# A change to a kernel

A Trainium2 kernel in Tile. Each change is traced through the code before it is run; then its result is given, and at the end why.

## The inputs

The reference program's inputs, by name, type and shape:

~~~text
x: float32 [8, 256, 256]
ctx_1024: float32 [8, 256, 256]
L0_attn_Wq: float32 [6, 256, 256]
L0_attn_bq: float32 [6, 256]
L0_attn_Wk: float32 [6, 256, 256]
L0_attn_bk: float32 [6, 256]
L0_attn_Wv: float32 [6, 256, 256]
L0_attn_bv: float32 [6, 256]
L0_attn_Wo: float32 [6, 256, 256]
L0_attn_bo: float32 [6, 256]
L0_attn_g1: float32 [6, 256]
L0_attn_be1: float32 [6, 256]
L0_attn_W1: float32 [6, 256, 1024]
L0_attn_b1: float32 [6, 1024]
L0_attn_W2: float32 [6, 1024, 256]
L0_attn_b2: float32 [6, 256]
L0_attn_g2: float32 [6, 256]
L0_attn_be2: float32 [6, 256]
L0_attn_gf: float32 [256]
L0_attn_bf: float32 [256]
L0_xattn_wq1: float32 [16, 16, 16]
L0_xattn_wk1: float32 [16, 16, 16]
L0_xattn_wq2: float32 [16, 16, 16]
L0_xattn_wk2: float32 [16, 16, 16]
L0_xattn_wv: float32 [16, 16, 16]
L0_xattn_wo: float32 [256, 256]
L0_xattn_gain: float32 []
L0_ffn_cn_w1: float32 [256, 256]
L0_ffn_cn_b1: float32 [256]
L0_ffn_cn_w2: float32 [256, 128]
L0_ffn_cn_b2: float32 [128]
L0_ffn_cn_w3: float32 [128, 64]
L0_ffn_cn_b3: float32 [64]
L0_ffn_cn_w4: float32 [64, 1]
L0_ffn_cn_b4: float32 [1]
L0_ffn_gc_w1: float32 [256, 128]
L0_ffn_gc_b1: float32 [128]
L0_ffn_gc_w2: float32 [128, 64]
L0_ffn_gc_b2: float32 [64]
L0_ffn_gc_w3: float32 [64, 1]
L0_ffn_gc_b3: float32 [1]
L0_ffn_adaptive_range: float32 [1]
~~~

## The kernel

This version passes the check below.

~~~python
import heapq
from contextlib import ExitStack
import concourse.bass as bass
import concourse.tile as tile
from concourse import mybir
from concourse.masks import make_identity
from concourse._compat import with_exitstack
F32 = mybir.dt.float32
F32R = mybir.dt.float32r
BF16 = mybir.dt.bfloat16
I32 = mybir.dt.int32
AF = mybir.ActivationFunctionType
ALU = mybir.AluOpType
AX = mybir.AxisListType
PSUM = bass.MemoryType.PSUM
DRAM = bass.MemoryType.DRAM
NB = 8
NLAY = 6
P = 128
TABLE = True
ORD = True
F_Q = 0.125
WB = 4
WR = 4
LAG = 1
HHB = 3
GROUPS = ((0, 1, 2, 3, 4, 5, 6, 7),)
G = 1 / 16
T_S = 11 * G
T_W = 24.5 * G
T_F = 34 * G
Q_T = (2 * G, 3 * G, 4 * G, 5 * G, 6 * G, 7 * G, 7.6 * G, 8.2 * G, 8.8 * G)
S_T = (0.0, 2 * G, 5.5 * G, 4 * G, 7.5 * G)
S_E = 0.9 * G
S_F = (10.5 * G, 11.1 * G, G)
U_O = (1.5, 2.0, 2.4)
U_B0 = 10.0
UH = 7.4
U_P2 = 30.0
U_SET = 49.0
U_DMA = (11.0, 14.0, 1.0)
U_XO = 6.0
U_FF = 9.5
U_SLOW = 4
SD = 8
U_DT = 0.5
P_L = 1.35
X_O = (8.0, 16.0, 18.5)
U_V = 26.0
FFP = 3.1
F_O = (1.45, 2.0, 2.85, 7.6, 11.4, 14.5)
W_T = (3 * G, 4.5 * G, 5.5 * G, 8 * G)
F_P = 0.16
W_P = 1
M_W = 1
M_F = 1
M_V = 0
M_L = 11
TAIL = True
W_A = (0.03, 0.06)
T_U = (0.8, 1.0)
T_FF = 1.0
NOW = [0.0]
T_UU = 49.0
T_END = 50.7
def run_tasks(tasks):
    heap = [(t0, n, t0, ln, mk, None) for n, (t0, ln, mk) in enumerate(tasks)]
    heapq.heapify(heap)
    while heap:
        t, n, t0, ln, mk, g = heapq.heappop(heap)
        NOW[0] = t
        if g is None:
            g = mk()
            if g is None:
                continue
        try:
            f = next(g)
        except StopIteration:
            continue
        heapq.heappush(heap, (t0 + ln * f, n, t0, ln, mk, g))
@with_exitstack
def decoder_kernel(ctx: ExitStack, tc: tile.TileContext, A, out, nlay=NLAY, groups=GROUPS):
    nc = tc.nc
    pe, act, dve, pool, sp = nc.tensor, nc.scalar, nc.vector, nc.gpsimd, nc.sync
    cpool = ctx.enter_context(tc.tile_pool(name="const", bufs=1))
    sbp = ctx.enter_context(tc.tile_pool(name="sb", bufs=1))
    psp = ctx.enter_context(tc.tile_pool(name="ps", bufs=1, space=PSUM))
    drp = ctx.enter_context(tc.tile_pool(name="dr", bufs=1, space=DRAM))
    def C(name, shape, dt=F32):
        return cpool.tile(list(shape), dt, name=name)
    def S(tag, shape, dt=F32, bufs=1):
        return sbp.tile(list(shape), dt, tag=tag, name=tag, bufs=bufs)
    def T2(tag, bufs, dt=F32):
        return S(tag, [P, 2, 256], dt, bufs)
    PSB = {"q": 4, "h": 2, "o": 1, "av": 1}
    def PS(tag="q"):
        return psp.tile([P, 2, 256], F32, tag=tag, name="p_" + tag, bufs=PSB[tag])
    def half(t):
        return slice(t * P, (t + 1) * P)
    last_op = {}
    def follow(key, ins):
        if key in last_op:
            tc.add_manual_dep(ins.ins, last_op[key].name,
                              mybir.DependencyInfo(mybir.DependencyClass.NoSync, mybir.DependencyReason.DATA), reason="order")
        last_op[key] = ins.ins
    def table_op(ins):
        if TABLE:
            follow("table", ins)
    def mm(o, **kw):
        ins = pe.matmul(o, **kw)
        if ORD:
            follow("pe", ins)
    def tp(*a):
        ins = pe.transpose(*a)
        if ORD:
            follow("pe", ins)
    def mm3(o, w, x, start=True, stop=True, late="x"):
        order = [[(wh, xh) for (wh, wl), (xh, xl) in zip(w, x)],
                 [(wl, xh) if late == "x" else (wh, xl) for (wh, wl), (xh, xl) in zip(w, x)],
                 [(wh, xl) if late == "x" else (wl, xh) for (wh, wl), (xh, xl) in zip(w, x)]]
        order = sum(order, [])
        for i, (l, r) in enumerate(order):
            mm(o, lhsT=l, rhs=r, start=start and i == 0, stop=stop and i == len(order) - 1)
    xr = [C(f"xr{b}", [P, 2, 256]) for b in range(NB)]
    x_in = A["x"].rearrange("b (t p) d -> b p t d", p=P)
    out_v = out.rearrange("b (t p) d -> b p t d", p=P)
    sp.dma_start(out=xr[groups[0][0]], in_=x_in[groups[0][0]])
    ident = C("ident", [P, P])
    make_identity(nc, ident)
    maskT = C("maskT", [P, P])
    pool.memset(maskT, 1.0)
    pool.affine_select(maskT, maskT, [[-1, P]], ALU.is_ge, 0.0, base=0, channel_multiplier=1)
    maskT4 = maskT.unsqueeze(1).to_broadcast([P, 4, P])
    eo = C("eo", [P, 2])
    dve.tensor_reduce(eo, ident.rearrange("p (g e d) -> p e g d", e=2, d=16), AX.XY, ALU.add)
    epc = C("epc", [P, 1])
    dve.tensor_reduce(epc, ident.rearrange("p (c r) -> p c r", r=32)[:, :, 16:17], AX.XY, ALU.add)
    dve.tensor_scalar(epc, epc, 1e-6, None, ALU.mult)
    npass = nlay * len(groups)
    W = {}
    raws = {}
    def wload(kind, w, j=0):
        if w >= npass:
            return
        l = w % nlay
        r = T2("wraw", WR)
        if kind in "qkvo":
            sp.dma_start(out=r, in_=A["L0_attn_W" + kind][l].rearrange("(k p) n -> p k n", p=P))
        elif kind == "1":
            sp.dma_start(out=r, in_=A["L0_attn_W1"][l].rearrange("(k p) (j n) -> j p k n", p=P, n=256)[j])
        else:
            sp.dma_start(out=r, in_=A["L0_attn_W2"][l].rearrange("(j k p) n -> j p k n", p=P, k=2)[j])
        raws[kind, w, j] = r
    seq = [("q", 0), ("k", 0), ("v", 0), ("o", 0), ("1", 0)]
    for j in range(1, 4):
        seq += [("1", j), ("2", j - 1)]
    seq += [("2", 3)]
    nload = [0]
    def wnext(n):
        for _ in range(n):
            if nload[0] < npass * len(seq):
                kind, j = seq[nload[0] % len(seq)]
                wload(kind, nload[0] // len(seq), j)
                nload[0] += 1
    def wprep(kind, w, j=0):
        if w >= npass:
            return
        i = w * len(seq) + seq.index((kind, j))
        if i > 0:
            wnext(i + WR - nload[0])
        r = raws.pop((kind, w, j))
        tag = {"1": "w1", "2": "w2"}.get(kind, "wa")
        h = T2(tag + "h", WB, F32R)
        lo = T2(tag + "l", WB, F32R)
        dve.tensor_copy(h, r)
        (dve if w else pool).tensor_tensor(lo, r, h, ALU.subtract)
        W[kind, w, j] = (h, lo)
    bqk1 = C("bqk1", [P, 2, NLAY, 2])
    one = C("one", [P, 1])
    dve.memset(one, 1.0)
    mhalf = C("mhalf", [P, 2])
    dve.memset(mhalf, -0.5)
    bcol = C("bcol", [P, 72])
    rowd = drp.tile([18, 256], F32, name="rowd")
    def prep_biases():
        qkraw = T2("hf", 3).rearrange("p a b -> p (a b)")[0:24, 0:P]
        sp.dma_start(out=qkraw[0:12], in_=A["L0_attn_bq"].rearrange("l (c p) -> (l c) p", p=P))
        sp.dma_start(out=qkraw[12:24], in_=A["L0_attn_bk"].rearrange("l (c p) -> (l c) p", p=P))
        pt = PS()
        tp(pt[:, 0, 0:24], qkraw, ident[0:24, 0:24])
        dve.tensor_scalar(bqk1.rearrange("p a l c -> p (a l c)"), pt[:, 0, 0:24], 1.0, None, ALU.add)
        craw = T2("hf", 3).rearrange("p a b -> p (a b)")[0:72, 0:P]
        sp.dma_start(out=craw[0:48], in_=A["L0_attn_b1"].rearrange("l (c p) -> (l c) p", p=P))
        sp.dma_start(out=craw[48:60], in_=A["L0_attn_b2"].rearrange("l (c p) -> (l c) p", p=P))
        sp.dma_start(out=craw[60:72], in_=A["L0_attn_bo"].rearrange("l (c p) -> (l c) p", p=P))
        pt = PS()
        tp(pt[:, 0, 0:72], craw, ident[0:72, 0:72])
        dve.tensor_copy(bcol[:, 0:48], pt[:, 0, 0:48])
        dve.tensor_scalar(bcol[:, 48:72], pt[:, 0, 48:72], -1.0, None, ALU.mult)
        ra = T2("hf", 3)[0:18, 0, :]
        rb = T2("hf", 3)[0:18, 0, :]
        pool.memset(rb, 0.0)
        sp.dma_start(out=ra[0:6], in_=A["L0_attn_bv"])
        sp.dma_start(out=ra[6:12], in_=A["L0_attn_bo"])
        sp.dma_start(out=ra[12:18], in_=A["L0_attn_b2"])
        sp.dma_start(out=rb[7:12], in_=A["L0_attn_be2"][0:5])
        sp.dma_start(out=rb[12:18], in_=A["L0_attn_be1"])
        dve.tensor_tensor(ra, ra, rb, ALU.add)
        sp.dma_start(out=rowd, in_=ra)
    gb = {}
    def rload(which, w):
        if w < npass:
            t = S("row" + which, [P, 256], bufs=1)
            sp.dma_start(out=t, in_=rowd[6 * "vof".index(which) + w % nlay].unsqueeze(0).to_broadcast([P, 256]))
            gb[which, w] = t.unsqueeze(1).to_broadcast([P, 2, 256])
    def gload(which, w):
        if w < npass:
            l = w % nlay
            t = S("gb" + which, [P, 256], bufs=1)
            sp.dma_start(out=t, in_=A["L0_attn_g" + which][l].unsqueeze(0).to_broadcast([P, 256]))
            gb[which, w] = t.unsqueeze(1).to_broadcast([P, 2, 256])
    def b1col(l, f):
        return bcol[:, l * 8 + f:l * 8 + f + 1]
    def b2col(l, c):
        return bcol[:, 48 + l * 2 + c:49 + l * 2 + c]
    def bocol(l, c):
        return bcol[:, 60 + l * 2 + c:61 + l * 2 + c]
    def rstd_of(var, n, eng=None):
        e = eng or dve
        v = S("nv", [P, 32], bufs=2)[:, 0:n]
        if n == 2:
            z = S("nz", [P, 32], bufs=3)[:, 0:n]
            pool.tensor_scalar(v, var, 1e-5, 1.0, ALU.add, ALU.mult)
            pool.tensor_tensor(z, v, mhalf, ALU.pow)
            return z
        t = S("nt", [P, 32], bufs=2)[:, 0:n]
        z = S("nz", [P, 32], bufs=3)[:, 0:n]
        dve.tensor_scalar(v, var, 1e-5, None, ALU.add)
        dve.tensor_scalar(t.bitcast(I32), v.bitcast(I32), 1, None, ALU.logical_shift_right)
        dve.tensor_scalar(z.bitcast(I32), t.bitcast(I32), -1, 0x5F3759DF, ALU.mult, ALU.add)
        for _ in range(3):
            e.tensor_tensor(t, z, z, ALU.mult)
            if e is dve:
                e.scalar_tensor_tensor(t, t, -0.5, v, ALU.mult, ALU.mult)
                e.scalar_tensor_tensor(z, t, 1.5, z, ALU.add, ALU.mult)
            else:
                e.tensor_tensor(t, t, v, ALU.mult)
                e.tensor_scalar(t, t, -0.5, 1.5, ALU.mult, ALU.add)
                e.tensor_tensor(z, z, t, ALU.mult)
        return z
    def moments(y):
        st = S("bst", [P, 2, 6], bufs=2)
        mv = S("bmv", [P, 2, 2], bufs=2)
        for t in range(2):
            dve.bn_stats(st[:, t, :], y[:, t, :])
        for t in range(2):
            dve.bn_aggr(mv[:, t, :], st[:, t, :])
        return mv
    def normalize(y):
        mv = moments(y)
        z = rstd_of(mv[:, :, 1], 2)
        for t in range(2):
            dve.tensor_scalar(y[:, t, :], y[:, t, :], mv[:, t, 0:1], z[:, t:t + 1], ALU.subtract, ALU.mult)
    def normalize2(y, t0, step, eng=pool):
        mv = moments(y)
        z = rstd_of(mv[:, :, 1], 2, eng)
        nb = S("nb", [P, 2], bufs=2)
        eng.tensor_scalar(nb, mv[:, :, 0], -1.0, None, ALU.mult)
        eng.tensor_tensor(nb, nb, z, ALU.mult)
        yield t0 + step
        for t in range(2):
            act.activation(y[:, t, :], y[:, t, :], AF.Identity, scale=z[:, t:t + 1], bias=nb[:, t:t + 1])
    def affine(y, g, r, mode, t0):
        if mode == 1:
            mv = moments(y)
            for t in range(2):
                dve.scalar_tensor_tensor(y[:, t, :], y[:, t, :], mv[:, t, 0:1], g[:, t, :], ALU.subtract, ALU.mult)
            z = rstd_of(mv[:, :, 1], 2)
            for t in range(2):
                if r is None:
                    dve.tensor_scalar(y[:, t, :], y[:, t, :], z[:, t:t + 1], None, ALU.mult)
                else:
                    dve.scalar_tensor_tensor(y[:, t, :], y[:, t, :], z[:, t:t + 1], r[:, t, :], ALU.mult, ALU.add)
            yield t0
            return
        if mode == 2:
            mv = moments(y)
            z = rstd_of(mv[:, :, 1], 2)
            nb = S("nb", [P, 2], bufs=2)
            dve.scalar_tensor_tensor(nb, mv[:, :, 0], -1.0, z, ALU.mult, ALU.mult)
            yield t0
            for t in range(2):
                act.activation(y[:, t, :], y[:, t, :], AF.Identity, scale=z[:, t:t + 1], bias=nb[:, t:t + 1])
        else:
            normalize(y)
            yield t0
        pool.tensor_tensor(y, y, g, ALU.mult)
        if r is not None:
            pool.tensor_tensor(y, y, r, ALU.add)
    def transposed(y, tag="q"):
        pt = PS(tag)
        for t in range(2):
            for c in range(2):
                tp(pt[:, c, half(t)], y[:, t, half(c)], ident)
        return pt
    def to_T(y, bias, tag="q"):
        pt = transposed(y, tag)
        h = T2("xTh", 2, F32R)
        lo = T2("xTl", 2, F32R)
        yield 0.02
        for c in range(2):
            act.activation(h[:, c, :], pt[:, c, :], AF.Identity, bias=bias(c))
        yield 0.05
        for c in range(2):
            dve.scalar_tensor_tensor(lo[:, c, :], pt[:, c, :], bias(c), h[:, c, :], ALU.add, ALU.subtract)
        return h, lo
    st = {}
    stq, stk = [], []
    vaug = [C(f"vaug{i}", [P, 2, 16, 17]) for i in range(3)]
    for v in vaug:
        pool.memset(v[:, :, :, 16:17], 1.0)
    av_bank = PS("av")
    dve.memset(av_bank, 0.0)
    def split3(o, x, r, eng):
        (act.copy if eng == "act" else dve.tensor_copy)(o[:, 0, :], x)
        pool.tensor_tensor(r, x, o[:, 0, :], ALU.subtract)
        dve.tensor_copy(o[:, 1, :], r)
        pool.tensor_tensor(o[:, 2, :], r, o[:, 1, :], ALU.subtract)
    def flat(t):
        return t.rearrange("p a n -> p (a n)")
    def xload(b):
        if b != groups[0][0]:
            sp.dma_start(out=xr[b], in_=x_in[b])
        pool.tensor_tensor(xr[b], xr[b], gb["o", 0], ALU.add)
    def stage_q(w, b, k, last):
        l = w % nlay
        xh, xl = yield from to_T(xr[b], lambda c: bocol(l, c))
        yield Q_T[0]
        xs = [(xh[:, c, :], xl[:, c, :]) for c in range(2)]
        q2 = S("stq", [P, 2, 2, 256], F32, 4)
        kf = T2("kf", 5)
        us_, es = (q2[:, 0], kf), []
        for a, kind in enumerate("qk"):
            wh, wl = W[kind, w, 0]
            ps = PS()
            for m in range(2):
                mm3(ps[:, m, :], [(wh[:, c, half(m)], wl[:, c, half(m)]) for c in range(2)], xs)
                act.activation(us_[a][:, m, :], ps[:, m, :], AF.Identity, bias=bqk1[:, a, l, m:m + 1])
                yield Q_T[1 + 2 * a + m]
            if last:
                wprep(kind, w + 1)
            e = T2("qe", 2)
            act.activation(e, us_[a], AF.Relu, scale=-1.0, bias=one)
            es.append(e)
        wh, wl = W["v", w, 0]
        ps = PS()
        va = vaug[k % 3]
        for t in range(2):
            mm3(ps[:, t, :], [(xh[:, c, half(t)], xl[:, c, half(t)]) for c in range(2)],
                [(wh[:, c, :], wl[:, c, :]) for c in range(2)], late="w")
            yield Q_T[5 + t]
        for a in range(2):
            table_op(act.activation(es[a], es[a], AF.Exp, scale=-1.0))
        vr = gb["v", w].rearrange("p t (h m) -> p t h m", m=16)
        dve.tensor_tensor(va[:, :, :, 0:16], ps.rearrange("p t (h m) -> p t h m", m=16), vr, ALU.add)
        if last:
            wprep("v", w + 1)
            rload("v", w + 1)
        yield Q_T[7]
        dve.tensor_tensor(es[0], es[0], us_[0], ALU.max)
        for e in range(2):
            pool.tensor_scalar(q2[:, e], es[0], eo[:, e:e + 1], 1.0, ALU.mult, ALU.mult)
        yield Q_T[8]
        dve.tensor_tensor(kf, kf, es[1], ALU.max)
        st[b] = dict(v=va, q=q2, k=kf)
    def send(o, i):
        follow("sp", sp.dma_start(out=o, in_=i))
    def fill(tq, tk, dq, dk, h):
        for j, n in ((0, 3), (1, 2), (2, 1)):
            o = slice((0, 48, 80)[j], (48, 80, 96)[j])
            send(tq[o], dq[j].rearrange("(d h) n -> d (h n)", h=h).unsqueeze(0).to_broadcast([n, 16, 2048]))
            send(tk[o], dk[0:n].rearrange("j (d h) n -> j d (h n)", h=h))
    def stage_s(w, b, k):
        d = st[b]
        va, q2, kf = d["v"], d["q"], d["k"]
        avs = S("avs", [P, 4, 256])
        o = av_bank
        def scores(o4, m, jt):
            n = 256 if jt else P
            for g in range(4):
                r = slice(32 * g, 32 * g + 32)
                mm(o4[g].rearrange("p (e n) -> p e n", e=2), lhsT=kf[r, m, half(jt)], rhs=q2[r, :, m, 0:n], start=True, stop=True)
        def av(m, a1, a0):
            for s in range(2):
                for jt in (1, 0):
                    for c in range(4):
                        g, e, n = 2 * s + c // 2, c % 2, 256 if jt else P
                        r = a1[g // 2][:, g % 2, e, :] if jt else a0[g][:, m, half(e)]
                        mm(o[32 * c:32 * c + 17, s, 0:n], lhsT=va[:, jt, 8 * m + 4 * s + c, :], rhs=r,
                           start=jt == 1, stop=jt == 0, tile_position=(0, 32 * c))
        yield S_T[0]
        ps = [PS("q") for g in range(4)]
        for m in range(2):
            scores([ps[g][:, m, :] for g in range(4)], m, 0)
        yield S_T[0] + S_E
        a0 = [T2("a1", 4) for g in range(4)]
        for g in range(4):
            dve.tensor_tensor(a0[g].rearrange("p m (e n) -> p (m e) n", e=2), ps[g].rearrange("p m (e n) -> p (m e) n", e=2), maskT4, ALU.mult)
        a1s = []
        def second(m):
            yield S_T[2 + 2 * m]
            av(m, a1s[m], a0)
            yield S_T[2 + 2 * m] + S_E
            act.activation(avs[:, 2 * m:2 * m + 2, :], o, AF.Identity, bias=epc)
        for m in range(2):
            yield S_T[1 + 2 * m]
            ps = [PS("q") for g in range(4)]
            scores([flat(p) for p in ps], m, 1)
            yield S_T[1 + 2 * m] + S_E
            a1 = [S("stk", [P, 2, 2, 256], F32, 4) for i in range(2)]
            for g in range(4):
                act.copy(a1[g // 2][:, g % 2], ps[g])
            for g in range(4):
                x = a1[g // 2][:, g % 2, :, P:256]
                pool.affine_select(x, x, [[0, 2], [-1, P]], ALU.is_ge, 0.0, base=0, channel_multiplier=1)
            a1s.append(a1)
        for m in range(2):
            yield from second(m)
        ot = T2("hf", 3)
        for t in range(2):
            yield S_F[0] + S_F[2] * t
            pt = PS("q")
            for hg in range(4):
                tp(flat(pt)[:, half(hg)], avs[:, hg, half(t)], ident)
            yield S_F[1] + S_F[2] * t
            p3 = flat(pt).rearrange("p (h n) -> p h n", n=32)
            rd = S("rd", [P, 16, 1], bufs=2)
            dve.reciprocal(rd, p3[:, :, 16:17])
            dve.tensor_tensor(ot[:, t, :].rearrange("p (h n) -> p h n", n=16), p3[:, :, 0:16], rd.to_broadcast([P, 16, 16]), ALU.mult)
        d["o"] = ot
    def stage_w(w, b, k, last):
        pt = transposed(st[b]["o"], "q")
        num = T2("num", 1, F32R)
        rb = T2("rb2", 1, F32R)
        yield W_A[0]
        act.copy(num, pt)
        yield W_A[1]
        dve.tensor_tensor(rb, pt, num, ALU.subtract)
        yield W_T[0]
        wh, wl = W["o", w, 0]
        ps = PS("h")
        for t in range(2):
            mm3(ps[:, t, :], [(num[:, c, half(t)], rb[:, c, half(t)]) for c in range(2)],
                [(wh[:, c, :], wl[:, c, :]) for c in range(2)], late="w")
            yield W_T[1 + t]
        y = xr[b]
        dve.tensor_tensor(y, ps, y, ALU.add)
        if last:
            wprep("o", w + 1)
        yield from affine(y, gb["1", w], gb["f", w], M_W, W_T[3])
        if last:
            gload("1", w + 1)
            rload("f", w + 1)
    def stage_f(w, b, k, last):
        l = w % nlay
        xh, xl = yield from to_T(xr[b], lambda c: b2col(l, c), "h")
        xs = [(xh[:, c, :], xl[:, c, :]) for c in range(2)]
        hs = {}
        order = [(1, 0), (1, 1), (1, 2), (2, 0), (1, 3), (2, 1), (2, 2), (2, 3)]
        acc = None
        for n, (kind, j) in enumerate(order):
            t0 = F_P + n * F_Q
            yield t0
            wh, wl = W[str(kind), w, j]
            if kind == 1:
                ps = PS("h")
                for m in range(2):
                    mm3(ps[:, m, :], [(wh[:, c, half(m)], wl[:, c, half(m)]) for c in range(2)], xs)
                    if m == 1 or NOW[0] < T_UU:
                        yield t0 + (0.5, 0.8)[m] * F_Q
                hf = T2("hf", 3)
                for m in range(2):
                    table_op(act.activation(hf[:, m, :], ps[:, m, :], AF.Gelu, bias=b1col(l, 2 * j + m)))
                hs[j] = hf
            else:
                if acc is None:
                    acc = PS("o")
                hh, hl = hs[j]
                for t in range(2):
                    mm3(acc[:, t, :], [(hh[:, c, half(t)], hl[:, c, half(t)]) for c in range(2)],
                        [(wh[:, c, :], wl[:, c, :]) for c in range(2)], start=j == 0 and t == 0, stop=j == 3 and t == 1, late="w")
                    yield t0 + (0.5, 0.8)[t] * F_Q
            if last:
                wprep(str(kind), w + 1, j)
            if kind == 1:
                yield t0 + 1.15 * F_Q
                hh = T2("hh", HHB, F32R)
                hl = T2("hl", HHB, F32R)
                dve.tensor_copy(hh, hf)
                (pool if M_L >> j & 1 else dve).tensor_tensor(hl, hf, hh, ALU.subtract)
                hs[j] = (hh, hl)
        yield F_P + 8 * F_Q + 0.03
        y = xr[b]
        dve.tensor_tensor(y, acc, y, ALU.add)
        yield from affine(y, gb["2", w], gb["o", w + 1] if w + 1 < npass else rowb["be2"], M_F, F_P + 8 * F_Q + 0.18)
        if last:
            gload("2", w + 1)
            rload("o", w + 2)
    XA = {}
    gain = C("gain", [P, 1])
    identb = C("identb", [P, P], BF16)
    def prep_xattn():
        sp.dma_start(out=gain, in_=A["L0_xattn_gain"].unsqueeze(0).to_broadcast([P, 1]))
        mats = ("wq1", "wk1", "wq2", "wk2", "wv")
        raw = S("xraw", [P, 2 * len(mats), 16])
        for i, mat in enumerate(mats):
            for c in range(2):
                sp.dma_start(out=raw[:, 2 * i + c, :], in_=A["L0_xattn_" + mat].rearrange("(c h) e d -> c (h e) d", c=2)[c])
        bdm = T2("px", 1).rearrange("p a b -> p (a b)")[:, 0:P]
        pool.memset(bdm, 1.0)
        bd3 = bdm.rearrange("p (h d) -> p h d", d=16)
        pool.affine_select(bd3, bd3, [[-16, 8], [0, 16]], ALU.is_ge, 0.0, base=0, channel_multiplier=1)
        pool.affine_select(bd3, bd3, [[16, 8], [0, 16]], ALU.is_ge, 0.0, base=15, channel_multiplier=-1)
        dve.tensor_copy(identb, ident)
        for v in vx:
            pool.memset(v, 0.0)
            pool.memset(v[:, :, :, 16:17], 1.0)
        yield 0.4
        mq = C("xm", [P, 2, 256])
        def block(o, i):
            dve.tensor_tensor(o.rearrange("p (h d) -> p h d", h=8), raw[:, i, :].unsqueeze(1).to_broadcast([P, 8, 16]), bd3, ALU.mult)
        for mp in range(2):
            bd = T2("fo", 2)
            for i in range(4):
                block(bd[:, i // 2, half(i % 2)], 4 * mp + i)
            yield 0.6 + 0.6 * mp
            pt = PS("q")
            for c in range(2):
                mm(pt[:, 0, half(c)], lhsT=bd[:, 0, half(c)], rhs=bd[:, 1, half(c)], start=True, stop=True)
            act.mul(mq[:, mp, :].rearrange("p (ch d h) -> p ch d h", ch=4, h=4),
                    pt[:, 0, :].rearrange("p (ch h d) -> p ch d h", ch=4, h=4), 0.25)
            yield 0.9 + 0.6 * mp
        wv = C("xwv", [P, 2, P])
        bd = T2("fo", 2)
        for c in range(2):
            block(bd[:, 0, half(c)], 8 + c)
            dve.tensor_copy(bd[:, 1, half(c)].rearrange("p (x d h) -> p x d h", x=2, h=4), bd[:, 0, half(c)].rearrange("p (x h d) -> p x d h", x=2, h=4))
        yield 1.8
        pt = PS("q")
        for c in range(2):
            tp(pt[:, 0, half(c)], bd[:, 1, half(c)], ident)
        w3 = wv.rearrange("p c (h e) -> p (c h) e", e=16)
        p3 = pt[:, 0, :].rearrange("p (h e) -> p h e", e=16)
        sm = S("osm", [P, 16], bufs=1)
        dve.tensor_reduce(sm, p3, AX.X, ALU.add)
        dve.tensor_scalar(sm, sm, 1.0 / 16, None, ALU.mult)
        dve.tensor_tensor(w3, p3, sm.unsqueeze(2).to_broadcast([P, 16, 16]), ALU.subtract)
        yield 2.0
        wo = drp.tile([P, 2, 256], F32, name="xwo")
        raw2 = T2("fo", 2)
        sp.dma_start(out=raw2, in_=A["L0_xattn_wo"].rearrange("(t p) f -> p t f", p=P))
        yield 2.3
        pt = transposed(raw2, "q")
        wt = T2("fo", 2)
        act.copy(wt, pt)
        sp.dma_start(out=wo, in_=wt)
        XA.update(m=mq, wv=wv, wo=wo)
    rowb = {}
    def prep_rows():
        for nm, src in (("be2", A["L0_attn_be2"][nlay - 1]), ("gf", A["L0_attn_gf"]), ("bf", A["L0_attn_bf"])):
            t = C("row_" + nm, [P, 256])
            sp.dma_start(out=t, in_=src.unsqueeze(0).to_broadcast([P, 256]))
            rowb[nm] = t.unsqueeze(1).to_broadcast([P, 2, 256])
    def stage_p(b):
        y = xr[b]
        x0 = T2("px", 1)
        send(x0, x_in[b])
        yield from normalize2(y, 0.0, 0.14)
        pool.tensor_tensor(x0, x0, rowb["bf"], ALU.add)
        yield 0.27
        pool.tensor_tensor(y, y, rowb["gf"], ALU.mult)
        pool.tensor_tensor(y, y, x0, ALU.add)
        yield 0.40
        yield from normalize2(y, 0.40, 0.14)
    xst = {}
    vx = [C(f"vx{i}", [P, 2, 8, 32]) for i in range(3)]
    cnt = {}
    def turn(key, n):
        cnt[key] = cnt.get(key, -1) + 1
        return cnt[key] % n
    def PU(kind):
        if kind == "v":
            return PS("av")
        if NOW[0] < T_END:
            return PS("q")
        if kind == "1":
            return PS("qqo"[turn("1", 3)])
        return PS("q" if kind == "2" else "h")
    def ET():
        return T2(*(("wraw", WR), ("a1", 4))[turn("e", 2)])
    def us(x):
        return x / 25.0
    def setup_u(b, c):
        cx = S("cx", [P, 2, P], bufs=2)
        send(cx, A["ctx_1024"].rearrange("b (t p) d -> b p t d", p=P)[b, :, :, half(c)])
        yield us(3)
        cq = S("cq", [P, 2, P], bufs=1)
        pool.tensor_copy(cq.rearrange("p t (x d h) -> p (t x) d h", x=2, h=4), cx.rearrange("p t (x h d) -> p (t x) d h", x=2, h=4))
        yield us(4.6)
        pt = PU("x")
        for t in range(2):
            tp(pt[:, 0, half(t)], xr[b][:, t, half(c)], ident)
            tp(pt[:, 1, half(t)], cq[:, t, :], ident)
        yield us(5.1)
        xc = T2("wah", WB, F32R).bitcast(F32)
        act.copy(xc, pt)
        yield us(5.9)
        kp = S("pc", [P, 3, 512], BF16, 2)[:, :, 0:256]
        dk = drp.tile([3, P, 256], BF16, tag="xk", name="xk", bufs=4)
        split3(kp, xc[:, 1, :], S("kr", [P, 256]), "act")
        ps = PU("x")
        for mp in range(2):
            mm(ps[:, mp, :], lhsT=XA["m"][:, mp, half(c)], rhs=xc[:, 0, :], start=True, stop=True)
        yield us(7.1)
        qf = T2("wal", WB, F32R).bitcast(F32)
        act.copy(qf, ps)
        yield us(7.8)
        qp = S("pc", [P, 3, 512], BF16, 2)
        dq = drp.tile([3, P, 512], BF16, tag="xq", name="xq", bufs=4)
        split3(qp, flat(qf), flat(qf), "act")
        if c == 0:
            xst[b] = {}
        va = vx[turn("vx", 3)]
        xst[b].update({c: (dk, dq, va)})
        yield us(U_DMA[0])
        send(dk.rearrange("j p n -> p j n"), kp)
        yield us(U_DMA[1])
        send(dq.rearrange("j p n -> p j n"), qp)
        yield us(U_V)
        pv = PU("x")
        for t in range(2):
            mm(pv[:, 0, half(t)], lhsT=xc[:, 1, half(t)], rhs=XA["wv"][:, c, :], start=True, stop=True)
        yield us(U_V + 0.6)
        act.copy(va[:, :, :, 0:16], pv[:, 0, :].rearrange("p (t h m) -> p t h m", t=2, m=16))
    def stage_u(b, c, hh, u):
        if u < SD:
            stq.append(S("stq" if u < 4 else "stk", [P, 8, 256], BF16, 4))
            stk.append(S("kf", [P, 4, 256], BF16, 5) if u < 5 else S("w1h", [P, 4, 256], BF16, WB))
            pool.memset(stk[u][96:98], 1.0)
        tq, tk = stq[u % SD], stk[u % SD]
        dk, dq, va = xst[b][c]
        rs = slice(64 * hh, 64 * hh + 64)
        fill(flat(tq), flat(tk), dq[:, rs], dk[:, rs], 4)
        nm = S("nm", [P, 2, 8], bufs=2)
        pend = []
        for i in range(8):
            h, s = i // 2, i % 2
            yield us(U_B0 + i * UH / 8)
            ps = PU("1")
            for mp in range(2):
                mm(ps[:, mp, :], lhsT=tq[0:96, 2 * h + mp, half(s)], rhs=tk[0:96, h, :], start=True, stop=True)
            yield us(U_B0 + i * UH / 8 + 0.45)
            dve.tensor_reduce(nm[:, s, 2 * h:2 * h + 2], ps, AX.X, ALU.max)
        t = U_B0 + UH * 7 / 8 + U_O[0]
        yield us(t)
        nx = S("nx", [P, 2, 2, 8], BF16, bufs=2)
        pool.tensor_scalar(nm, nm, -1.0, 1.0, ALU.mult, ALU.mult)
        pool.tensor_copy(nx[:, :, 0, :], nm)
        pool.tensor_tensor(nx[:, :, 1, :], nm, nx[:, :, 0, :], ALU.subtract)
        yield us(t + U_O[2])
        pt = PU("x")
        for s in range(2):
            mm(pt[0:16, 0, half(s)], lhsT=nx[:, s].rearrange("p j n -> p (j n)"), rhs=identb, start=True, stop=True)
        yield us(t + U_O[2] + 0.4)
        mx = S("mx", [16, 256], BF16, bufs=2)
        act.copy(mx, pt[0:16, 0, :])
        yield us(t + U_O[2] + 0.4 + U_DMA[2])
        send(tq[96:98], mx)
    def stage_u2(b, c, hh, u):
        tq, tk = stq[u % SD], stk[u % SD]
        if u % 4 == 0:
            xst[b]["oc"] = T2("fo", 2)
        oc = xst[b]["oc"]
        va = xst[b][c][2]
        po = PU("v")
        for mp in range(2):
            es = []
            for h in range(4):
                t = (4 * mp + h) * UH / 8
                yield us(t)
                ps = PU("2")
                for k in range(2):
                    mm(ps[:, k, :], lhsT=tk[0:98, h, half(k)], rhs=tq[0:98, 2 * h + mp, :], start=True, stop=True)
                yield us(t + 0.5)
                e = ET()
                table_op(act.activation(e, ps, AF.Exp))
                es.append(e)
            yield us(t + U_O[1])
            for k in range(2):
                for h in range(4):
                    mm(po[32 * h:32 * h + 32, mp, :], lhsT=va[:, k, 4 * hh + h, :], rhs=es[h][:, k, :],
                       start=k == 0, stop=k == 1, tile_position=(0, 32 * h))
        t += U_O[1]
        yield us(t + 1.4)
        ov = T2("qe", 2)
        act.copy(ov, po)
        yield us(t + 2.2)
        pt = PU("x")
        for mp in range(2):
            for s in range(2):
                tp(pt[:, mp, half(s)], ov[:, mp, half(s)], ident)
        yield us(t + 2.9)
        p5 = pt.rearrange("p m (s h n) -> p m s h n", s=2, h=4)
        rc = S("rc", [P, 2, 2, 4], bufs=2)
        dve.reciprocal(rc, p5[:, :, :, :, 16])
        pool.tensor_scalar(rc[:, 1], rc[:, 1], gain, 1.0, ALU.mult, ALU.mult)
        c0 = (8 * c + 4 * hh) * 16
        og = oc[:, :, c0:c0 + 64].rearrange("p s (h n) -> p s h n", h=4)
        o2 = S("o2", [P, 2, 2, 4, 16], bufs=2)
        dve.tensor_tensor(o2.rearrange("p m s h n -> p (m s) h n"), p5[:, :, :, :, 0:16].rearrange("p m s h n -> p (m s) h n"),
                          rc.rearrange("p m s h -> p (m s) h").unsqueeze(3).to_broadcast([P, 4, 4, 16]), ALU.mult)
        pool.tensor_tensor(og, o2[:, 0], o2[:, 1], ALU.subtract)
    def stage_xo(b):
        oc = xst[b]["oc"]
        vr = S("ovr", [P, 32], bufs=1)
        sq = T2("hh", HHB, F32R).bitcast(F32)
        wo = T2("hl", HHB, F32R).bitcast(F32)
        send(wo, XA["wo"])
        o3 = oc.rearrange("p t (h m) -> p (t h) m", m=16)
        act.activation(sq, oc, AF.Square)
        yield us(0.7)
        dve.tensor_reduce(vr, sq.rearrange("p t (h m) -> p (t h) m", m=16), AX.X, ALU.add)
        dve.tensor_scalar(vr, vr, 1.0 / 16, None, ALU.mult)
        z = rstd_of(vr, 32, pool)
        yield us(X_O[0])
        on = T2("hh", HHB, F32R).bitcast(F32)
        pool.tensor_tensor(on.rearrange("p t (h m) -> p (t h) m", m=16), o3, z.unsqueeze(2).to_broadcast([P, 32, 16]), ALU.mult)
        yield us(X_O[1])
        pt = PU("x")
        for t in range(2):
            for c in range(2):
                tp(pt[:, c, half(t)], on[:, t, half(c)], ident)
        oT = T2("hl", HHB, F32R).bitcast(F32)
        yield us(X_O[1] + 0.6)
        act.copy(oT, pt)
        yield us(X_O[2])
        y = xr[b]
        ps = PU("x")
        for t in range(2):
            for c in range(2):
                mm(ps[:, t, :], lhsT=oT[:, c, half(t)], rhs=wo[:, c, :], start=c == 0, stop=c == 1)
        yield us(X_O[2] + 2.0)
        dve.tensor_tensor(y, ps, y, ALU.add)
        yield from normalize2(y, us(X_O[2] + 2.0), us(3.0))
    FW = {}
    def prep_ffn():
        def keep(nm, shape, src, parts=P):
            t = C("f_" + nm, [P] + shape)
            sp.dma_start(out=t[0:parts], in_=src)
            FW[nm] = t[0:parts]
        def col(x):
            return x.unsqueeze(1)
        keep("w4", [1], A["L0_ffn_cn_w4"], 64)
        keep("g2", [64], A["L0_ffn_gc_w2"])
        keep("g3", [1], A["L0_ffn_gc_w3"], 64)
        keep("cb1", [2], A["L0_ffn_cn_b1"].rearrange("(c p) -> p c", p=P))
        keep("cb2", [1], col(A["L0_ffn_cn_b2"]))
        keep("cb3", [1], col(A["L0_ffn_cn_b3"]), 64)
        keep("gb1", [1], col(A["L0_ffn_gc_b1"]))
        keep("gb2", [1], col(A["L0_ffn_gc_b2"]), 64)
        for nm, src in (("cb4", "cn_b4"), ("gb3", "gc_b3"), ("ar", "adaptive_range")):
            keep(nm, [1], A["L0_ffn_" + src].unsqueeze(0).to_broadcast([P, 1]))
        for nm in ("cb4", "gb3"):
            dve.tensor_scalar(FW[nm], FW[nm], 0.5, None, ALU.mult)
        ars = C("f_ars", [P, 3])
        dve.tensor_scalar(ars[:, 0:1], FW["ar"], 0.3, None, ALU.mult)
        dve.tensor_scalar(ars[:, 1:2], FW["ar"], 0.7, None, ALU.mult)
        FW["ars"] = ars
    def prep_mix():
        raw = [T2("hf", 3), T2("num", 1, F32R).bitcast(F32)]
        sp.dma_start(out=raw[0], in_=A["L0_ffn_cn_w1"].rearrange("(k p) n -> p k n", p=P))
        r2 = raw[1][:, :, 0:P]
        r3 = raw[1][:, 0, P:P + 64]
        sp.dma_start(out=r2, in_=A["L0_ffn_cn_w2"].rearrange("(k p) n -> p k n", p=P))
        sp.dma_start(out=r3, in_=A["L0_ffn_cn_w3"])
        g1 = T2("px", 1)[:, :, 0:P]
        sp.dma_start(out=g1, in_=A["L0_ffn_gc_w1"].rearrange("(k p) n -> p k n", p=P))
        yield 0.3
        for t in (raw[0], g1):
            dve.tensor_scalar(t[64:P, 0, :], t[64:P, 0, :], -1.0, None, ALU.mult)
        hi, lo = T2("xTh", 2, F32R), T2("xTl", 2, F32R)
        h2, l2 = T2("xTh", 2, F32R), T2("xTl", 2, F32R)
        yield 0.4
        for h, x in ((hi, raw[0]), (h2[:, :, 0:P], r2), (h2[:, 0, P:P + 64], r3)):
            dve.tensor_copy(h, x)
        yield 0.5
        for l, h, x in ((lo, hi, raw[0]), (l2[:, :, 0:P], h2[:, :, 0:P], r2), (l2[:, 0, P:P + 64], h2[:, 0, P:P + 64], r3)):
            pool.tensor_tensor(l, x, h, ALU.subtract)
        FW.update(c1=(hi, lo), c2=(h2[:, :, 0:P], l2[:, :, 0:P]), c3=(h2[:, 0, P:P + 64], l2[:, 0, P:P + 64]), g1=g1, r2=r2, r3=r3)
    fst = {}
    def PF():
        return PS("qhqqhqo"[turn("f", 7)])
    def stage_ff(b, cyc):
        q1 = slice(64, 128)
        if cyc == 0:
            fst[b] = {"o": xr[b]}
            dve.tensor_scalar(xr[b][:, :, q1], xr[b][:, :, q1], -1.0, None, ALU.mult)
        d = fst[b]
        o = d["o"]
        yield us(1.0)
        pt = PF()
        for t in range(2):
            for c in range(2):
                tp(pt[:, c, half(t)], o[:, t, half(c)], ident)
        xh, xl = T2("wah", WB, F32R), T2("wal", WB, F32R)
        yield us(F_O[0])
        act.copy(xh, pt)
        if cyc == 2:
            pool.tensor_tensor(xr[b], xr[b], o, ALU.add)
            d["xo"] = xr[b]
        yield us(F_O[1])
        dve.tensor_tensor(xl, pt, xh, ALU.subtract)
        if cyc == 0:
            sm = S("gsum", [P, 2], bufs=2)
            dve.tensor_reduce(sm, pt, AX.X, ALU.add)
            dve.tensor_scalar(sm, sm, 1.0 / 256, None, ALU.mult)
        yield us(F_O[2])
        hf = T2("hf", 3)
        ch, cl = FW["c1"]
        ps = [PF(), PF()]
        for m in range(2):
            mm3(ps[m][:, 0, :], [(ch[:, c, half(m)], cl[:, c, half(m)]) for c in range(2)], [(xh[:, c, :], xl[:, c, :]) for c in range(2)])
            yield us(F_O[2] + 0.7 + 0.7 * m)
            table_op(act.activation(hf[:, m, :], ps[m][:, 0, :], AF.Gelu, bias=FW["cb1"][:, m:m + 1]))
        if cyc == 0:
            pg = PF()
            for c in range(2):
                mm(pg[:, 0, 0:1], lhsT=FW["g1"][:, c, :], rhs=sm[:, c:c + 1], start=c == 0, stop=c == 1)
            g1 = S("gg1", [P, 1], bufs=3)
            table_op(act.activation(g1, pg[:, 0, 0:1], AF.Gelu, bias=FW["gb1"]))
        yield us(F_O[2] + 1.9)
        if cyc < 2:
            hh, hl = T2("hh", HHB, F32R), T2("hl", HHB, F32R)
            dve.tensor_copy(hh, hf)
            pool.tensor_tensor(hl, hf, hh, ALU.subtract)
        yield us(F_O[3])
        ps = PF()
        if cyc < 2:
            ch, cl = FW["c2"]
            mm3(ps[:, 0, :], [(ch[:, c, :], cl[:, c, :]) for c in range(2)], [(hh[:, c, :], hl[:, c, :]) for c in range(2)])
        else:
            for c in range(2):
                mm(ps[:, 0, :], lhsT=FW["r2"][:, c, :], rhs=hf[:, c, :], start=c == 0, stop=c == 1)
        yield us(F_O[3] + 0.7)
        h23 = T2("a1", 4)
        h2 = h23[:, 0, :]
        table_op(act.activation(h2, ps[:, 0, :], AF.Gelu, bias=FW["cb2"]))
        if cyc == 0:
            pg = PF()
            mm(pg[0:64, 0, 0:1], lhsT=FW["g2"], rhs=g1, start=True, stop=True)
            g2 = S("gg2", [64, 1], bufs=3)
            table_op(act.activation(g2, pg[0:64, 0, 0:1], AF.Gelu, bias=FW["gb2"]))
        yield us(F_O[3] + 1.2)
        if cyc < 2:
            hs = T2("hh", HHB, F32R)
            dve.tensor_copy(hs[:, 0, :], h2)
            pool.tensor_tensor(hs[:, 1, :], h2, hs[:, 0, :], ALU.subtract)
        yield us(F_O[4])
        ps = PF()
        if cyc < 2:
            mm3(ps[0:64, 0, :], [FW["c3"]], [(hs[:, 0, :], hs[:, 1, :])])
        else:
            mm(ps[0:64, 0, :], lhsT=FW["r3"], rhs=h2, start=True, stop=True)
        yield us(F_O[4] + 0.4)
        h3 = h23[0:64, 1, :]
        table_op(act.activation(h3, ps[0:64, 0, :], AF.Gelu, bias=FW["cb3"]))
        if cyc == 0:
            pg = PF()
            mm(pg[:, 0, 0:1], lhsT=g2.to_broadcast([64, P]), rhs=FW["g3"], start=True, stop=True)
            gt = S("gt", [P, 1], bufs=2)
            table_op(act.activation(gt, pg[:, 0, 0:1], AF.Tanh, bias=FW["gb3"], scale=0.5))
            base = S("base", [P, 1], bufs=8)
            dve.scalar_tensor_tensor(base, gt, 1.0, FW["ars"][:, 1:2], ALU.add, ALU.mult)
            dve.tensor_tensor(base, base, FW["ar"], ALU.subtract)
            dve.tensor_scalar(base, base, 0.1, None, ALU.add)
            d["base"] = base
        yield us(F_O[5])
        pz = PF()
        for t in range(2):
            mm(pz[:, 0, t:t + 1], lhsT=h3[:, half(t)], rhs=FW["w4"], start=True, stop=True)
        yield us(F_O[5] + 0.2)
        cp = S("cp", [P, 4], bufs=3)
        table_op(act.activation(cp[:, 0:2], pz[:, 0, 0:2], AF.Tanh, bias=FW["cb4"], scale=0.5))
        yield us(F_O[5] + 0.5)
        dve.tensor_scalar(cp[:, 0:2], cp[:, 0:2], 1.0, FW["ars"][:, 0:1], ALU.add, ALU.mult)
        dve.tensor_scalar(cp[:, 0:2], cp[:, 0:2], d["base"], None, ALU.add)
        dve.tensor_scalar(cp[:, 2:4], cp[:, 0:2], -1.0, None, ALU.mult)
        yield us(F_O[5] + 1.0)
        base_o = o
        if cyc == 2:
            base_o = d["xo"]
        no = T2(("w1h", "w1l", "w2h", "w2l")[2 * (cyc % 2) + b // 4], WB, F32R).bitcast(F32)
        for t in range(2):
            for q in range(2):
                dve.scalar_tensor_tensor(no[:, t, half(q)], o[:, t, half(1 - q)], cp[:, 2 * q + t:2 * q + t + 1], base_o[:, t, half(q)], ALU.mult, ALU.add)
        d["o"] = no
        if cyc == 2:
            y = no
            yield us(F_O[5] + 2.2)
            dve.tensor_scalar(y[:, :, q1], y[:, :, q1], -1.0, None, ALU.mult)
            yield from normalize2(y, us(F_O[5] + 2.2), us(2.5), dve if b % 2 else pool)
            sp.dma_start(out=out_v[b], in_=y)
    tasks = []
    def hook(t, f):
        tasks.append((t, 0.0, f))
    base = 0.0
    k = 0
    ready = {}
    for gi, grp in enumerate(groups):
        n = len(grp)
        per = max(n, 4)
        for l in range(nlay):
            w = gi * nlay + l
            for i, b in enumerate(grp):
                s = base + i
                last = i == n - 1
                if l == 0 and i:
                    hook(0.4 * i, lambda b=b: xload(b))
                tasks.append((s, 1.0, lambda w=w, b=b, k=k, last=last: stage_q(w, b, k, last)))
                tasks.append((s + T_S, 1.0, lambda w=w, b=b, k=k: stage_s(w, b, k)))
                tasks.append((s + T_W, 1.0, lambda w=w, b=b, k=k, last=last: stage_w(w, b, k, last)))
                tasks.append((s + T_F, 1.0, lambda w=w, b=b, k=k, last=last: stage_f(w, b, k, last)))
                ready[b] = s + T_F + 1.6
                k += 1
            base += per
    ntask = len(tasks)
    end1 = base - per + n - 1 + T_F + 1.4
    nu = 0
    order = [b for grp in groups for b in grp]
    t_u = T_UU - 48 + 8 * nlay
    for i, b in enumerate(order):
        tasks.append((max(ready[b], t_u - us(U_SET) - P_L), 1.0, lambda b=b: stage_p(b)))
        for n in range(4):
            c, hh = n // 2, n % 2
            if hh == 0:
                tasks.append((t_u - us(U_SET), 1.0, lambda b=b, c=c: setup_u(b, c)))
            a = (b, c, hh, nu)
            tasks.append((t_u - us(U_P2), 1.0, lambda a=a: stage_u(*a)))
            tasks.append((t_u, 1.0, lambda a=a: stage_u2(*a)))
            nu += 1
            t_end = t_u
            t_u += U_DT if nu < U_SLOW else us(UH)
        tasks.append((t_end + us(UH + U_XO), 1.0, lambda b=b: stage_xo(b)))
    t_f = t_u + us(U_FF)
    tasks.append((t_f - 2.0, 1.0, prep_mix))
    for cyc in range(3):
        for i, b in enumerate(order):
            tasks.append((t_f + us(8 * cyc + i) * FFP, 1.0, lambda b=b, cyc=cyc: stage_ff(b, cyc)))
    if not TAIL:
        del tasks[ntask:]
    first_post = min(ready.values())
    hook(max(first_post - 6, 3), prep_rows)
    tasks.append((max(first_post - 6, 3), 1.0, prep_xattn))
    hook(max(first_post - 2, 5), prep_ffn)
    wnext(WR)
    wprep("q", 0)
    prep_biases()
    for kk in "kv":
        wprep(kk, 0)
    rload("o", 0)
    rload("v", 0)
    xload(groups[0][0])
    rload("f", 0)
    gload("1", 0)
    gload("2", 0)
    hook(2.9, lambda: rload("o", 1))
    def first(part):
        for kind, j in part:
            wprep(kind, 0, j)
    hook(0.7, lambda: first(seq[3:7]))
    hook(1.3, lambda: first(seq[7:]))
    run_tasks(tasks)
_INS = [
    "x", "ctx_1024",
    "L0_attn_Wq", "L0_attn_bq", "L0_attn_Wk", "L0_attn_bk", "L0_attn_Wv", "L0_attn_bv", "L0_attn_Wo", "L0_attn_bo",
    "L0_attn_g1", "L0_attn_be1", "L0_attn_W1", "L0_attn_b1", "L0_attn_W2", "L0_attn_b2", "L0_attn_g2", "L0_attn_be2",
    "L0_attn_gf", "L0_attn_bf",
    "L0_xattn_wq1", "L0_xattn_wk1", "L0_xattn_wq2", "L0_xattn_wk2", "L0_xattn_wv", "L0_xattn_wo", "L0_xattn_gain",
    "L0_ffn_cn_w1", "L0_ffn_cn_b1", "L0_ffn_cn_w2", "L0_ffn_cn_b2", "L0_ffn_cn_w3", "L0_ffn_cn_b3", "L0_ffn_cn_w4", "L0_ffn_cn_b4",
    "L0_ffn_gc_w1", "L0_ffn_gc_b1", "L0_ffn_gc_w2", "L0_ffn_gc_b2", "L0_ffn_gc_w3", "L0_ffn_gc_b3", "L0_ffn_adaptive_range",
]
def kernel(**inputs):
    import numpy as _np
    import concourse.bacc as _bacc
    from concourse.bass_utils import run_bass_kernel_spmd as _run
    nc = _bacc.Bacc("TRN2", target_bir_lowering=False, num_devices=1)
    arrays, args = {}, {}
    for name in _INS:
        a = _np.ascontiguousarray(inputs[name])
        if a.ndim == 0:
            a = a.reshape(1)
        arrays[f"in_{name}_dram"] = a
        args[name] = nc.dram_tensor(f"in_{name}_dram", a.shape, mybir.dt.from_np(a.dtype), kind="ExternalInput").ap()
    out = nc.dram_tensor("out_0_dram", (8, 256, 256), F32, kind="ExternalOutput").ap()
    with tile.TileContext(nc, schedule_with_timeline_sim=True) as tc:
        decoder_kernel(tc, args, out)
    r = _run(nc, [arrays], core_ids=[0])
    return r.results[0]["out_0_dram"]
~~~

## The check

Each version is built for the chip and then run in the instruction-level simulator with its race detector on. The run must end, and the outputs must be finite and agree with the reference within bounds. A version can fail by a data race, a semaphore race, a deadlock, NaN or inf, wrong values, a read of memory that it has not written, or a refusal by the build. The simulator fills memory that was never written with NaN and refuses most reads of bytes that still belong to an earlier tile. Tile gives a tile its slot at its first write; tiles of one tag take their slots in the order in which the code first writes them, while other ready work may be reordered; a deadlock over slots is found when the kernel is built.

## Change 1, to the kernel above

~~~diff
--- before.py
+++ after.py
@@ -37,8 +37,9 @@
 U_B0 = 10.0
 UH = 7.4
 U_P2 = 30.0
-U_SET = 49.0
-U_DMA = (11.0, 14.0, 1.0)
+U_SET = 58.0
+U_CX = 14.0
+U_DMA = (20.0, 23.0, 1.0)
 U_XO = 6.0
 U_FF = 9.5
 U_SLOW = 4
@@ -46,7 +47,7 @@
 U_DT = 0.5
 P_L = 1.35
 X_O = (8.0, 16.0, 18.5)
-U_V = 26.0
+U_V = 35.0
 FFP = 3.1
 F_O = (1.45, 2.0, 2.85, 7.6, 11.4, 14.5)
 W_T = (3 * G, 4.5 * G, 5.5 * G, 8 * G)
@@ -603,28 +604,25 @@
     def setup_u(b, c):
         cx = S("cx", [P, 2, P], bufs=2)
         send(cx, A["ctx_1024"].rearrange("b (t p) d -> b p t d", p=P)[b, :, :, half(c)])
-        yield us(3)
-        cq = S("cq", [P, 2, P], bufs=1)
-        pool.tensor_copy(cq.rearrange("p t (x d h) -> p (t x) d h", x=2, h=4), cx.rearrange("p t (x h d) -> p (t x) d h", x=2, h=4))
-        yield us(4.6)
+        yield us(U_CX)
         pt = PU("x")
         for t in range(2):
             tp(pt[:, 0, half(t)], xr[b][:, t, half(c)], ident)
-            tp(pt[:, 1, half(t)], cq[:, t, :], ident)
-        yield us(5.1)
+            tp(pt[:, 1, half(t)], cx[:, t, :].rearrange("p (x h d) -> p x d h", x=2, h=4), ident)
+        yield us(U_CX + 0.5)
         xc = T2("wah", WB, F32R).bitcast(F32)
         act.copy(xc, pt)
-        yield us(5.9)
+        yield us(U_CX + 1.3)
         kp = S("pc", [P, 3, 512], BF16, 2)[:, :, 0:256]
         dk = drp.tile([3, P, 256], BF16, tag="xk", name="xk", bufs=4)
         split3(kp, xc[:, 1, :], S("kr", [P, 256]), "act")
         ps = PU("x")
         for mp in range(2):
             mm(ps[:, mp, :], lhsT=XA["m"][:, mp, half(c)], rhs=xc[:, 0, :], start=True, stop=True)
-        yield us(7.1)
+        yield us(U_CX + 2.5)
         qf = T2("wal", WB, F32R).bitcast(F32)
         act.copy(qf, ps)
-        yield us(7.8)
+        yield us(U_CX + 3.2)
         qp = S("pc", [P, 3, 512], BF16, 2)
         dq = drp.tile([3, P, 512], BF16, tag="xq", name="xq", bufs=4)
         split3(qp, flat(qf), flat(qf), "act")
~~~

### Trace

1. Diff, in order.
- `U_SET` 49 to 58, new `U_CX = 14.0`, `U_DMA` to (20, 23, 1), `U_V` 26 to 35: these set the emission times of `setup_u` and of `stage_p`, which reads `U_SET`.
- `setup_u`: the `cq` tile (tag "cq", 1 buffer) and its `pool.tensor_copy` go. `cx` (tag "cx", 2 buffers, [128,2,128] F32) becomes a direct transpose operand through a [128,2,16,4] view. The yields move from 3/4.6/5.1/5.9/7.1/7.8 to 14/14.5/15.3/16.5/17.2 us. PSUM "q"/"h", "wah", "wal", "pc", "kr" and the DRAM tags "xk", "xq" are touched at shifted times.

2. Permutation. Before, `cq` held column (x d h) taken from `cx` column (x h d), with x=2, h=4, d=16. Now `cx[:, t, :].rearrange("p (x h d) -> p x d h", x=2, h=4)` walks steps 64, 1, 16 with counts 2, 16, 4. Output partition 64x+4d+h receives cx column 64x+16h+d. Partition 1 gets column 16, as `cq` column 1 did, and partition 127 gets column 127. The values in `pt[:, 1]` are identical.

3. Is the view legal as the data operand of a transpose? Dim 0 keeps one row per partition, so the partition rule holds. The later steps stay inside the 128-element row, since 64+15+48=127. An operand carries start, step and count pairs in a 4-D layout, and three free dims fit. The dtypes are F32 for `cx`, `ident` and PSUM. The Trainium skill's fast-weight-load column-step constraint concerns non-fp32 weights, so it does not apply. The element count is 128, equal to the output's partitions. What stays open is whether the builder's shape check on this operand compares the free size as a product or wants two dims. Printed matmuls use multi-dim `rhs` (`q2[r, :, m, 0:n]`), while every printed `lhsT` is 2-D, and `nx` is flattened explicitly. The builder's code is not printed, so a residual risk of refusal remains.

4. Who writes `cx` before the read? `send(cx, ...)` covers all of [P,2,P]. The former wait of Pool on the DMA, and of TensorE on Pool, becomes TensorE on the DMA. Tile tracks the read through the tile's view, so the semaphore is generated. `cq` has no other reader.

5. Can "cx" with two slots invert? For b=0, `t_u` is 49, 49.5, 50, 50.5; b=1 starts at 50.796 and each later unit adds 0.296. Setups start at `t_u - 2.32`: 46.68, 47.68, 48.476, 49.068, then every 0.592. Each `cx` is last read at +0.56, before even the next setup, so a third `send` follows in program order the reads that free its slot. The "sp" chain therefore cannot hang on a later transpose.

6. Does `stage_p` still come after the layers? It starts at `max(ready[b], t_u - 2.32 - 1.35)`. b=0: max(43.725, 45.33). b=1: max(44.725, 47.126). b=7: t_u = 50.796+6*1.184 = 57.9, giving 54.23 against 50.725. Its last write of `xr[b]` is emitted at +0.54; b=0: 45.87. The transpose reads at 46.68+0.56 = 47.24. The order of write before read is kept.

7. Moving `stage_p` 0.36 earlier shifts its small tiles. "px" lives 0.27 with starts at least 1.184 apart. `prep_mix` takes "px" at about 57.46, after b=7 has finished. "nb" has 2 slots: b=7 of `stage_p` holds one over 54.23 to 54.37, and a `stage_xo` holds one over about 54.224 to 54.344. That makes two live at once; the next is taken at 54.63. Two slots are just enough. "nz" has 3: the 32-column `z` of `stage_xo` lives 0.29 and sees one allocation by `stage_p`; during layers, `stage_w` and `stage_f` take one each per unit, and use it without a yield. No cycle.

8. "wah"/"wal" reuse. Could `xc` take a slot whose weight is still to be read later in the PE chain? `xc` for b=0, c=0 is emitted at 46.68+0.58 = 47.26 (was 47.244) and takes layer 5's q slot. The last q matmul, batch 7, m=1, is emitted at 47+0.1875 = 47.1875. `qf` comes at 47.34. The k slot is wanted at 48.26, with last k reads at 47.3125. v goes at 49.056 against 47.4375, and o at 49.648 against about 48.83. Every overwrite follows its last reader.

9. PSUM "q", 4 banks, with `follow("pe", ...)` fixing TensorE order. The danger is a half-written bank wrapped before its second matmul group. Setup takes banks at 47.24 and 47.292, formerly 47.224 and 47.276. `stage_q` of batch 7 holds q from 47.125 to 47.1875 and k from 47.25 to 47.3125. Old and new both put `pt` before k's allocation and one bank inside k's span, and four slots absorb that. v holds 47.375 to 47.4375, and only the two `stage_s` output banks at .34375 and .40625 lie near. Later setups meet no `stage_q`. Groups written by setup are emitted at one instant. This closes.

10. The switch at `T_END = 50.7`: setup transposes fall at 50.22 and 50.812 (formerly 50.204 and 50.796), so none changes side. "h" serves both, and `stage_f`'s last "h" tile is near 49.8.

11. Downstream order. `dk` is sent at -2.32+0.8 = -1.52 and `dq` at -1.40 relative to `t_u`, exactly the earlier values (-1.96+0.44 and +0.56). `stage_u` fills at -1.2 and finds `xst[b][c]`, set at -1.632. `va` is written at -0.896, as before, and read only after 0. The yields 17.2, 20, 23, 35 rise. "pc" and "kr" keep their spans relative to each other, with 8 us of life against 14.8 us spacing.

12. Space only shrinks: `cq` frees 1 KiB per partition. `x0` and `cx` take nothing new.

13. Weighing. Values, slots, PE order and cross-stage order close by count. The riskiest new access is the strided 3-free-dim `cx` view on TensorE; its operand rules close it, and `send(cx, ...)` covers its bytes. The tightest slot count is "nb". The forecast is a pass, with a build refusal over the transpose operand's shape as the main alternative, then a slot deadlock.

Verdict before the run: it passes the check (chance of passing: 77 in 100).

### Result

The version was refused by the build.

~~~text
AssertionError: matmul: the stationary operand (lhsT) lowers to [[256, 128], [64, 2], [1, 16], [16, 4]], which must be a [K, M] pattern with exactly one free dimension (got 4 dims including the partition dim); slice or rearrange lhsT so its free dims merge (the compiler back end: "RHS AP can only have one free dimension")
  line 980, in decoder_kernel: run_tasks(tasks)
  line 78, in run_tasks: f = next(g)
  line 611, in setup_u: tp(pt[:, 1, half(t)], cx[:, t, :].rearrange("p (x h d) -> p x d h", x=2, h=4), ident)
  line 115, in tp: ins = pe.transpose(*a)
~~~

## Why change 1 failed

Another version passed the same check. Against the failing version:

~~~diff
--- before.py
+++ after.py
@@ -604,11 +604,14 @@
     def setup_u(b, c):
         cx = S("cx", [P, 2, P], bufs=2)
         send(cx, A["ctx_1024"].rearrange("b (t p) d -> b p t d", p=P)[b, :, :, half(c)])
+        yield us(U_CX - 4)
+        cq = S("cq", [P, 2, P], bufs=1)
+        pool.tensor_copy(cq.rearrange("p t (x d h) -> p (t x) d h", x=2, h=4), cx.rearrange("p t (x h d) -> p (t x) d h", x=2, h=4))
         yield us(U_CX)
         pt = PU("x")
         for t in range(2):
             tp(pt[:, 0, half(t)], xr[b][:, t, half(c)], ident)
-            tp(pt[:, 1, half(t)], cx[:, t, :].rearrange("p (x h d) -> p x d h", x=2, h=4), ident)
+            tp(pt[:, 1, half(t)], cq[:, t, :], ident)
         yield us(U_CX + 0.5)
         xc = T2("wah", WB, F32R).bitcast(F32)
         act.copy(xc, pt)
~~~

`setup_u` hands `cx[:, t, :].rearrange("p (x h d) -> p x d h", x=2, h=4)` to `tp` as the data of `pe.transpose`. The Trainium skill's TensorE page gives a transpose as `out = in.T @ identity` and a matmul as `lhsT.T @ rhs`, so the data is the stationary operand. The view lowers to the printed `[[256, 128], [64, 2], [1, 16], [16, 4]]`: 256 is the row of the [P, 2, P] tile, followed by x, d and h.

The deciding rule comes from the message: `lhsT` must be a [K, M] pattern with exactly one free dimension. Two neighbouring dims merge only if the outer step equals the inner step times the inner count. For x over d that is 64 against 1*16 = 16, and for d over h it is 1 against 16*4 = 64. Neither pair merges, so three free dims remain and the builder asserts at the first `setup_u` to reach the line.

The repair restores `cq` and its `pool.tensor_copy`. Pool does the permutation through multi-dim patterns on its own operands, and `cq[:, t, :]` is then one free dim of step 1 and count 128. That cures the fault, because the same permuted values reach TensorE in a legal form. The later `U_CX`, `U_DMA` and `U_V` times stay in the passing version.

On a chip. The build refuses this version, so no program exists and nothing reaches a chip.

The trace in hindsight. Step 3 went wrong. It reached the right line and noted that "every printed `lhsT` is 2-D, and `nx` is flattened explicitly", but left the matter as "residual risk". It took the general 4-D operand layout as permission and cited a multi-dim `rhs`, which is the moving operand. It never established that `in_` of a transpose is the stationary one, which `out = in.T @ identity` shows. Step 2 already had steps 64, 1, 16 with counts 2, 16, 4, and a merge test on them was not made. The removed `cq` copy was itself a hint: it existed to make this operand contiguous. Step 13 then said "its operand rules close it", contradicting step 3, which had left it open.

Step 11 is also off: "pc" spans do not stay equal. From `split3` to `send`, `kp` goes from 5.1 to 4.7 us and `qp` from 6.2 to 5.8 us, so the tiles are held slightly shorter, which is harmless.

To carry over. When a change drops a staging copy and feeds a rearranged view to a matmul's `lhsT` or to the data input of `pe.transpose`, write out its [step, count] pairs and check that the free dims merge into one. A multi-dim `rhs` elsewhere in the kernel does not show that a multi-dim `lhsT` is allowed.
